# A change to a kernel

A Trainium2 kernel in raw Bass. Each change is traced through the code before it is run; then its result is given, and at the end why.

## The inputs

From the reference program:

~~~python
kernel_name = 'mk_adj_resnorm_d4_adj_r2_21c3e9'
~~~

The reference program's inputs, by name, type and shape:

~~~text
x: float32 [8192, 128]
adj: int32 [8192, 8192]
L0_gnn_a: float32 [256, 1]
L1_gnn_W_fc: float32 [128, 128]
L1_gnn_b_fc: float32 [128]
L1_gnn_w_att: float32 [256]
L1_gnn_b_att: float32 []
L2_gnn_W_w: float32 [128, 128]
L2_gnn_W_b: float32 [128]
L2_gnn_a: float32 [256, 1]
L3_gnn_W: float32 [128, 128]
L3_gnn_a: float32 [256, 1]
~~~

## The kernel

This version passes the check below. Parts that the changes do not touch are left out, as marked.

~~~python
from contextlib import ExitStack
import concourse.bass as bass
from concourse import mybir
P = 128
D = 128
TILES = 4
W = TILES * P
CHUNKS = 8
# ... lines 9 to 14 stand in the diff
AHEAD = 1
COMPARED = 2
SQUASHED = TILES - COMPARED
STEEP = 100.0
SLOPE = [0.01, None, 0.2, 0.2]
EPS = 1e-5
# ... lines 21 to 26 stand in the diff
AX = mybir.AxisListType
F32 = mybir.dt.float32
# ... lines 29 to 33 left out
class Chain:
    def __init__(self, engine, semaphore):
        self.engine, self.semaphore, self.at = engine, semaphore, 0
    def then(self, instruction):
        instruction.then_inc(self.semaphore, 1)
        self.at = self.at + 1
        self.engine.wait_ge(self.semaphore, self.at)
def gat4(nc, x, adj, a0, w1, b1, a1, w2, b2, a2, w3, a3, out):
    N = x.shape[0]
    NB = N // P
    S = NB // TILES
    PARTS = NB // PB
    NC = NB // 2
    TAIL = [6, 6, 6, 9]
    with ExitStack() as ctx:
        def sb(name, shape, dt, stack=ctx):
            return stack.enter_context(nc.sbuf_tensor(name, shape, dt))
        def sem(name):
            return ctx.enter_context(nc.semaphore(name))
        X = sb("X", [P, NB, D], F32)
        mask = sb("mask", [P, PARTS, TILES * PCOLS], U8)
        ident = sb("ident", [P, P], F32)
        ones = sb("ones", [P, P], F32)
        zeros = sb("zeros", [P, W], BF16)
        Wl = {1: sb("W1", [P, D], F32), 2: sb("W2", [P, D], F32), 3: sb("W3", [P, D], F32)}
# ... lines 59 to 61 left out
        bias_rows = {1: sb("bias1", [P, D], F32), 2: sb("bias2", [P, D], F32)}
# ... lines 63 to 74 left out
        tdiag = sb("tdiag", [P, P], F32)
        tmax = sb("tmax", [P, 1], F32)
        sbias = sb("sbias", [P, 1], F32)
        ccol = sb("ccol", [P, NB], F32)
        vcol = sb("vcol", [P, NB], F32)
        xsums = sb("xsums", [P, TILES, D], F32)
        xtot = sb("xtot", [P, 1], F32)
        xrows = sb("xrows", [P, P], F32)
        mean = sb("mean", [P, D], F32)
# ... lines 84 to 87 left out
        Z = sb("Z", [P, TILES, D], F32)
# ... lines 89 to 93 left out
        rstd = sb("rstd", [P, TILES], F32)
        shift = sb("shift", [P, TILES], F32)
# ... lines 96 to 104 stand in the diff
            bcols = sb("bcols", [P, P], F32, stack)
            adj_in = sb("adj_in", [P, TILES, PCOLS], I32, stack)
            bytes_in = sb("bytes_in", [P, TILES, PCOLS], U8, stack)
# ... lines 108 to 118 left out
        ps = ctx.enter_context(nc.psum_tensor("ps", [P, 8, 512], F32))
# ... lines 120 to 124 left out
        mask_saved = [sem(f"mask_saved{m}") for m in range(PARTS)]
        mask_loaded = [sem(f"mask_loaded{m}") for m in range(PARTS)]
# ... lines 127 to 129 left out
        half_made = sem("half_made")
# ... lines 131 to 134 left out
        arows_kept = sem("arows_kept")
        bias_scored = sem("bias_scored")
# ... lines 137 to 142 stand in the diff
        pair_made = sem("pair_made")
        pair_free = sem("pair_free")
# ... lines 145 to 162 left out
        tdiag_made = sem("tdiag_made")
        tparts_spread = sem("tparts_spread")
# ... lines 165 to 167 left out
        x_summed = sem("x_summed")
        xrows_made = sem("xrows_made")
        mean_summed = sem("mean_summed")
        mean_kept = sem("mean_kept")
        y_full_made = sem("y_full_made")
        y_raw_made = sem("y_raw_made")
# ... lines 174 to 179 stand in the diff
        w_made = sem("w_made")
        w_high_made = sem("w_high_made")
# ... lines 182 to 199 left out
        def sums0(slot):
            return ps[:, bass.ds(2 * slot, 2), :].rearrange("p k (t e) -> p (k t) e", t=2)
        def sumsT(slot):
            return ps[:, bass.ds(slot, 1), :].rearrange("p k i -> p (k i)")
        NAT = ps[:, 2:4, :].rearrange("p k (t e) -> p (k t) e", t=2)
        X_SUM = ps[:, 3, 0:1]
        T_SPREAD = ps[:, 5, 2 * P:3 * P]
        def mean_bank(l):
            return 4 if l else 3
        def mean_sums(l):
            return ps[:, mean_bank(l), 0:D] if l else ps[:, mean_bank(0), P:P + D]
        def mean_of(l):
            return ps[:, mean_bank(l), 0:D] if l else mean[:, :]
# ... lines 213 to 218 left out
        def w_sums(l, s):
            if l == 0:
                return ps[:, w_bank(s), :]
# ... lines 222 to 227 stand in the diff
            return (l - 1) * S + q
        block = ctx.enter_context(nc.Block())
        @block.sync
        def _(sp):
            def load_piece(s, m, t):
                g = s * PARTS + m
                if not (isinstance(g, int) and g == 0):
                    if t >= COMPARED:
                        if isinstance(g, int) and g == 1:
# ... lines 237 to 244 stand in the diff
                sp.dma_start(X[:, QB * xq * k:QB * xq * (k + 1), :].rearrange("p (c b) d -> p c (b d)", b=QB),
                             x_v[:, xq * k:xq * (k + 1), :]).then_inc(x_loaded[k], 16)
            for t in range(TILES):
                load_piece(0, 0, t)
            def superblock0(s, last):
                for m in range(PARTS):
                    for t in range(TILES):
                        if m + 1 < PARTS:
                            load_piece(s, m + 1, t)
                        elif not last:
                            load_piece(s + 1, 0, t)
                    sp.wait_ge(piece_kept, TILES * (s * PARTS + m + 1))
                    sp.sem_inc(sp_waited, 1)
                    sp.dma_start(scratch[s, m].bitcast(I32), words[:, m, :]).then_inc(mask_saved[m], 16)
# ... lines 259 to 262 left out
            def load_part(l, s, m):
                if l == 1 or (l == 2 and isinstance(s, int)):
                    sp.wait_ge(pair_made, ((l * S + s - 1) * PARTS + m + 1) * CHUNKS)
# ... lines 266 to 277 left out
        def _(pool):
            nc.gpsimd.memset(ident[:, :], 0.0).then_inc(ident_zeroed, 1)
# ... lines 280 to 283 left out
            pool.sem_inc(low_made, RING)
            def norm(l, s):
                pool.wait_ge(moments_made, 2 * (l * S + s + 1))
                nc.gpsimd.tensor_tensor(rstd[:, :], spread[:, :], power[:, :], ALU.pow).then_inc(rstd_made, 1)
                pool.wait_ge(rstd_made, l * S + s + 1)
                nc.gpsimd.tensor_tensor(shift[:, :], minus[:, :], rstd[:, :], ALU.mult).then_inc(norm_ready, 1)
            def low_w(n, columns):
                pool.wait_ge(w_high_made, n + 1)
                nc.gpsimd.tensor_tensor(w_low[:, columns], wcol[:, columns], w_high[:, columns].bitcast(F32),
                                        ALU.subtract).then_inc(w_low_made, 1)
            def add_new(l, s):
                n = l * S + s
                pool.wait_ge(x_new, n + 1)
                if not (isinstance(n, int) and n == 0):
# ... lines 298 to 304 stand in the diff
                pool.wait_ge(high_made, split_count(l, s, c + 1))
                nc.gpsimd.tensor_tensor(split_lo[:, c % RING, :], split[:, c % RING, :],
                                        split_hi[:, c % RING, :].bitcast(F32), ALU.subtract).then_inc(low_made, 1)
            def low_values(l, q):
                pool.wait_ge(y_high_made, y_count(l, q + 1))
                if l == 1:
                    b = slice(TILES * q, TILES * (q + 1))
                    nc.gpsimd.tensor_tensor(y1_r[:, b, 1, :], y1_raw[:, q % 2, :, :],
                                            y1_r[:, b, 0, :].bitcast(F32), ALU.subtract).then_inc(y_made, 1)
                else:
# ... lines 315 to 320 stand in the diff
                    if first and c % 2 == 1 and c // 2 + AHEAD < S:
                        low_values(l, c // 2 + AHEAD)
                    if c == 2 * CHUNKS - 1 and not first:
# ... lines 324 to 326 left out
            for l in range(LAYERS):
# ... lines 328 to 332 left out
                    for q in range(S if l == 1 else AHEAD):
                        low_values(l, q)
# ... lines 335 to 348 stand in the diff
                        add_new(l, s)
                else:
# ... lines 351 to 357 left out
        def _(act):
            act.sem_inc(x_kept, 16)
            act.dma_start(arows[0][:, :, :].rearrange("p h k -> p (h k)"),
                          a0.rearrange("(a k) -> a k", a=1).broadcast_to([P, 2 * D])).then_inc(scores_loaded, 16)
# ... lines 362 to 364 left out
            for l, w in ((1, w1), (2, w2), (3, w3)):
                act.dma_start(Wl[l][:, :], w).then_inc(consts_loaded, 16)
# ... lines 367 to 371 left out
            for l, w in ((1, w1), (2, w2), (3, w3)):
                act.dma_start(Wnat[l][:, 0:D], w[DL:D, :].broadcast_to([P, D])).then_inc(consts_loaded, 16)
# ... lines 374 to 383 stand in the diff
                if t == 0 and not (isinstance(s, int) and s == 0):
                    act.wait_ge(pair_made, ((s - 1) * PARTS + m + 1) * CHUNKS)
                    act.wait_ge(mask_saved[m], 16 * s)
                nc.scalar.activation(halves[:, m, t, :], ps[:, 4 + t, :].bitcast(U16), ACT.Copy)\
                    .then_inc(piece_kept, 1)
            def high_values(l, q):
# ... lines 390 to 398 left out
                    v = v.rearrange("p (c b) -> p c b", b=2)[:, :, 1]
                nc.scalar.activation(raw[:, q % 2, :, DL], v, ACT.Copy).then_inc(y_raw_made, 1)
# ... lines 401 to 407 stand in the diff
                    act.wait_ge(w_asked, s + 1)
                    act.sem_inc(act_waited, 1)
                    nc.scalar.activation(w, w, ACT.Exp, scale=1.0 - SLOPE[l]).then_inc(w_made, 1)
                    act.wait_ge(w_made, s + 1)
                    nc.scalar.activation(w_high[:, bass.ds(TILES * s, TILES)], w, ACT.Copy).then_inc(w_high_made, 1)
                if not (isinstance(n, int) and n == 0):
                    act.wait_ge(w_spread, n)
                act.sem_inc(act_waited, 1)
# ... lines 416 to 427 stand in the diff
                    act.wait_ge(pair_made, (s - 1) * NC)
                nc.scalar.activation(w_rows[:, bass.ds(s % 2, 1), :].rearrange("p a i -> p (a i)"),
                                     ps[:, w_bank(s), :], ACT.Copy).then_inc(w_kept, 1)
# ... lines 431 to 436 stand in the diff
                    if l:
                        nc.scalar.activation(wcol[:, :], wcol[:, :], ACT.Exp, scale=1.0 - SLOPE[l])\
                            .then_inc(w_made, 1)
                        act.wait_ge(w_made, S + l - 1)
                        nc.scalar.activation(w_high[:, :], wcol[:, :], ACT.Copy).then_inc(w_high_made, 1)
                nc.scalar.activation(vcol[:, :], vcol[:, :], ACT.Exp).then_inc(exps_made, 1)
                act.wait_ge(exps_made, l + 1)
# ... lines 444 to 459 stand in the diff
                for q in range(S if l == 1 else AHEAD):
                    high_values(l, q)
            def keep_sums(l, s):
                if l == 1:
                    act.wait_ge(pair_free, RING + (S + s + 1) * NC)
                else:
                    act.wait_ge(split_free, RING + split_count(l, s + 1, 0))
                nc.scalar.activation(aggr[:, :], sumsT(s % 2), ACT.Copy).then_inc(aggr_kept, 1)
# ... lines 468 to 470 left out
            def normalise(l, s):
                act.wait_ge(norm_ready, l * S + s + 1)
                if l < LAYERS - 1:
                    act.wait_ge(scored, (l + 1) * S + s)
                    if not (isinstance(s, int) and l * S + s == 0):
                        act.wait_ge(x_added, l * S + s)
                act.wait_ge(x_kept, 16 * (l * S + s + 1))
                for t in range(TILES):
                    last = nc.scalar.activation(Xnew[:, t, :], Z[:, t, :], ACT.Identity,
                                                bias=shift[:, t:t + 1], scale=rstd[:, t:t + 1])
                last.then_inc(x_new, 1)
                act.wait_ge(x_new, l * S + s + 1)
                if l < LAYERS - 1:
                    act.dma_start(X[:, bass.ds(TILES * s, TILES), :], Xnew[:, :, :]).then_inc(x_kept, 16)
# ... lines 485 to 510 stand in the diff
                if l == LAYERS - 1:
                    elu(s)
                normalise(l, s)
# ... lines 514 to 547 left out
                    tail(l, S - 1)
# ... lines 549 to 563 stand in the diff
                    last = pe.transpose(ps[:, 4 + t, c * P:(c + 1) * P],
                                        bytes32[:, t, c * P:(c + 1) * P], ident[:, :])
                last.then_inc(piece_turned, 1)
            pe.wait_ge(ident_made, 1)
            def make_constants():
                pe.wait_ge(consts_loaded, 16 * 12)
                pe.wait_ge(mean_kept, 1)
                for l in (1, 2, 3):
                    pe.transpose(ps[:, 2, 0:P], Wl[l][:, :], ident[:, :]).then_inc(w_turned, 1)
# ... lines 573 to 581 left out
                pe.matmul(ps[:, 2, 0:2], bcols[:, :], acol[2][:, :], start=True, stop=True)\
                    .then_inc(bias_scored, 1)
# ... lines 584 to 592 stand in the diff
                if l == 0 and not (isinstance(n, int) and n == 0):
                    pe.wait_ge(w_kept, n)
                if isinstance(n, int) and n == 0:
                    pe.wait_ge(ones_cast, 1)
                for part in range(2):
                    last = pe.matmul(w_sums(l, s), ones_r[:, :],
                                     w_diag[:, part, :, :].rearrange("p t i -> p (t i)"),
                                     start=part == 0, stop=part == 1)
                last.then_inc(w_spread, 1)
            def spread_tparts(l):
                pe.wait_ge(tdiag_made, l + 1)
                pe.matmul(T_SPREAD, ones[:, :], tdiag[:, :], start=True, stop=True).then_inc(tparts_spread, 1)
# ... lines 605 to 633 stand in the diff
                    pe.wait_ge(y0_made, 2)
                    pe.wait_ge(w_kept, 1)
            def superblock0(s, slot, first, last):
# ... lines 637 to 656 stand in the diff
                        if m == 3 and c == 0 and not last:
                            pe.wait_ge(w_kept, s + 2)
                        if c < TILES and (not end or not last):
                            turn_piece(s if not end else s + 1, (m + 1) % PARTS, c)
                        if m == 2 and c == CHUNKS - 1 and not last:
                            pe.wait_ge(piece_kept, TILES * (s * PARTS + 3) + 1)
                            spread_w(0, s + 1)
                if first:
                    pe.wait_ge(arows_kept, 3)
                    pe.wait_ge(bias_kept, 1)
            def natural_sums(l, s):
# ... lines 668 to 670 left out
                for t in range(TILES):
                    last = pe.matmul(NAT[:, t, 0:VC], aggr[:, t * P:(t + 1) * P], Wnat[l][:, :],
                                     start=t % 2 == 0, stop=True, skip_group_check=True)
                last.then_inc(rows_summed, 1)
            def superblock(l, s, first, last):
                to = sumsT(s % 2)
                for c in range(NC):
# ... lines 678 to 682 left out
                    if l == 1:
                        pe.wait_ge(pair_made, (S + s) * NC + c + 1)
                        for b in range(2):
                            for part in range(2):
                                mm = pe.matmul(to, y1_r[:, 2 * c + b, part, :], bits_r[:, c % RING, b, :],
                                               start=opens and b + part == 0, stop=ends and b + part == 2,
                                               skip_group_check=True)
                        mm.then_inc(pair_free, 1)
                    else:
                        pe.wait_ge(full_made, split_count(l, s, c + 1))
                        pe.matmul(to, y_full[:, c, :], full[:, c % RING, :], start=opens, stop=False,
                                  skip_group_check=True).then_inc(full_free, 1)
                        if first and c % 2 == 0:
                            pe.wait_ge(y_made, y_count(l, c // 2 + 1))
                        high, low = split_hi[:, c % RING, :], split_lo[:, c % RING, :]
# ... lines 698 to 701 left out
                        pe.matmul(to, y_split_r[:, c, 0, :], low, start=False, stop=ends,
                                  skip_group_check=True).then_inc(split_free, 1)
# ... lines 704 to 725 left out
        def _(dve):
            chain = Chain(dve, vec_step)
            nc.vector.memset(ones[:, :], 1.0).then_inc(fills_made, 1)
            nc.vector.memset(zeros[:, :], 0.0).then_inc(fills_made, 1)
            nc.vector.memset(half[:, :], -0.5 * STEEP).then_inc(half_made, 1)
            dve.wait_ge(fills_made, 1)
            nc.vector.tensor_copy(ones_r[:, :], ones[:, :]).then_inc(ones_cast, 1)
            def compare_piece(s, m, t):
                g = s * PARTS + m
                dve.wait_ge(adj_loaded[t], 16 * (g + 1))
# ... lines 736 to 742 stand in the diff
                for h in which or ((0, 1) if l in HAS_S else (1,)):
                    last = nc.vector.scalar_tensor_tensor(
                        (G, Z)[h][:, t, :], rows, 1.0, arows[l][:, h, :], ALU.mult, ALU.mult,
                        accum_out=scores[:, bass.ds(TILES * s + t, 1), h])
                if t == TILES - 1:
                    last.then_inc(scored, 1)
# ... lines 749 to 763 left out
            def make_constants():
                step = Chain(dve, const_step)
# ... lines 766 to 770 left out
                for l in bias_rows:
                    nc.vector.scalar_tensor_tensor(Wnat[l][:, 0:D], bias_rows[l][:, :], ident[:, DL:D],
                                                   Wnat[l][:, 0:D], ALU.mult, ALU.add).then_inc(wnat_made, 1)
                for l in (1, 2, 3):
# ... lines 775 to 777 left out
                    nc.vector.tensor_copy(WT[:, :], ps[:, 2, 0:P]).then_inc(w_turn_kept, 1)
# ... lines 779 to 786 left out
                nc.vector.tensor_copy(bdot[:, :], ps[:, 2, 0:2]).then_inc(bias_kept, 1)
# ... lines 788 to 790 left out
            def between(l):
                dve.wait_ge(scored, (l + 1) * S)
                chain.then(nc.vector.tensor_reduce(tpart[:, :], scores[:, :, 1], AX.X, ALU.max))
                dve.wait_ge(ident_made, 1)
                nc.vector.tensor_scalar(tdiag[:, :], ident[:, :], tpart[:, 0:1], None, ALU.mult)\
                    .then_inc(tdiag_made, 1)
                dve.wait_ge(tparts_spread, l + 1)
                chain.then(nc.vector.tensor_reduce(tmax[:, :], T_SPREAD, AX.X, ALU.max))
                chain.then(nc.vector.tensor_scalar(tcol[:, :], scores[:, :, 1], tmax[:, 0:1], None, ALU.subtract))
                if l != 1:
                    chain.then(nc.vector.tensor_scalar(ccol[:, :], tcol[:, :], -(1.0 - SLOPE[l]), CAP,
                                                       ALU.mult, ALU.min))
                    if l == 2:
                        chain.then(nc.vector.tensor_tensor(sbias[:, :], tmax[:, :], beta[:, :], ALU.add))
# ... lines 805 to 808 left out
                nc.vector.tensor_scalar(vcol[:, :], tcol[:, :], KAPPA, None, ALU.subtract)\
                    .then_inc(exponents_made, 1)
# ... lines 811 to 826 stand in the diff
                if l > 1:
                    v = vcol[:, :].rearrange("p (c b) -> p c b", b=2)
                    nc.vector.tensor_copy(y_full[:, :, DL], v[:, :, 0])
                    nc.vector.tensor_tensor(y_full[:, :, 0:DL],
# ... lines 831 to 836 stand in the diff
                for b in range(2):
                    if l < 2:
                        to, made = (pair, bits_r)[l][:, ring, b, :], pair_made
                    elif b == 0:
                        dve.wait_ge(full_free, split_count(l, s, CHUNKS * m) + c + 1)
                        to, made = full[:, ring, :], full_made
                    else:
                        dve.wait_ge(low_made, split_count(l, s, CHUNKS * m) + c + 1)
                        to, made = split[:, ring, :], split_made
                    k = 2 * c + b
                    bits = quads[:, m, :, bass.ds(k // QB, 1), :, k % QB].rearrange("p t c i -> p t (c i)")
                    weights = to.rearrange("p (t i) -> p t i", t=TILES)
                    if l == 1:
                        done = nc.vector.tensor_copy(weights, bits)
                    else:
                        rows = w_rows[:, slot, :] if l == 0 else ps[:, 6 + slot, :]
                        done = nc.vector.scalar_tensor_tensor(
                            weights, rows.rearrange("p (t i) -> p t i", t=TILES),
                            ccol[:, bass.ds(PB * m + c * 2 + b, 1)], bits, ALU.max, ALU.mult)
                    if b or l > 1:
                        done.then_inc(made, 1)
            def tail(l, s, slot, base):
                chain.at = base
# ... lines 860 to 866 stand in the diff
                chain.then(nc.vector.tensor_tensor(den[:, :], got[:, :, D], flag[:, :], ALU.add))
                chain.then(nc.vector.reciprocal(rinv[:, :], den[:, :]))
                yield
                dve.wait_ge(mean_summed if l else mean_kept, l + 1)
# ... lines 871 to 902 left out
                dve.sem_inc(dve_waited, 1)
# ... lines 904 to 907 left out
                nc.vector.tensor_scalar(minus[:, :], mv[:, :, 0], -1.0, None, ALU.mult).then_inc(moments_made, 1)
            def superblock(l, s, slot, first, last, base):
                for m in range(PARTS):
# ... lines 911 to 918 left out
                    if l == 0 and first and m == 0:
                        constants = make_constants()
# ... lines 921 to 927 stand in the diff
                            score_s(s + 1, c)
# ... lines 929 to 969 left out
~~~

## The check

Each version is built for the chip and then run in the instruction-level simulator with its race detector on. The run must end, and the outputs must be finite and agree with the reference within bounds. A version can fail by a data race, a semaphore race, a deadlock, NaN or inf, wrong values, a read of memory that it has not written, or a refusal by the build. The simulator fills memory that was never written with NaN and refuses most reads of bytes that still belong to an earlier tile.

## Change 1, to the kernel above

~~~diff
--- before.py
+++ after.py
@@ -9,6 +9,8 @@
 PB = 2 * CHUNKS
 PCOLS = PB * P
 RING = 8
+RING0 = 4
+SLOTS0 = 2
 QB = 4
 QUADS = PB // QB
 LAYERS = 4
@@ -21,6 +23,7 @@
 KAPPA = 8.0
 CAP = 78.0
 VC = D + 1
+VP = D + 2
 DL = D - 1
 ALU = mybir.AluOpType
 ACT = mybir.ActivationFunctionType
@@ -96,9 +99,12 @@
         Xnew = sb("Xnew", [P, TILES, D], F32)
         aggr = sb("aggr", [P, W], F32)
         with ExitStack() as stack:
-            pair = sb("pair", [P, RING, 2, W], F32, stack)
+            pair = sb("pair", [P, RING0, 2, W], F32, stack)
+            high0 = sb("high0", [P, SLOTS0, W], F32R, stack)
+            low0 = sb("low0", [P, SLOTS0, W], F32R, stack)
             w_rows = sb("w_rows", [P, 2, W], F32, stack)
-            y = sb("y", [P, NB, VC], F32, stack)
+            y0 = sb("y0", [P, 3 * NB // 4, VC], F32, stack)
+            y0_r = sb("y0_r", [P, NB // 4, 2, VP], F32R, stack)
             arows[0] = sb("arows0", [P, 2, D], F32, stack)
             avec = sb("avec", [P, 2, P], F32, stack)
             WT = sb("WT", [P, D], F32, stack)
@@ -137,6 +143,9 @@
         wnat_made = sem("wnat_made")
         piece_compared = sem("piece_compared")
         piece_first = sem("piece_first")
+        piece_early = sem("piece_early")
+        high0_made = sem("high0_made")
+        low0_made = sem("low0_made")
         piece_squashed = sem("piece_squashed")
         piece_turned = sem("piece_turned")
         piece_kept = sem("piece_kept")
@@ -174,6 +183,8 @@
         y_high_made = sem("y_high_made")
         y0_made = sem("y0_made")
         y0_more = sem("y0_more")
+        y0_high = sem("y0_high")
+        y0_low = sem("y0_low")
         y_made = sem("y_made")
         s_scored = sem("s_scored")
         w_asked = sem("w_asked")
@@ -222,6 +233,14 @@
             return ps[:, bass.ds(6 + s % 2, 1), :].rearrange("p a i -> p (a i)")
         def w_count(l, s):
             return s_before[l] + s
+        def is_split0(c, b):
+            return b == 1 and c % 2 == 1
+        def split0(m, c):
+            return m * QUADS + c // 2
+        def full0(m, k):
+            return 3 * (m * QUADS + k // QB) + k % QB
+        def split0_count(s, n):
+            return s * PARTS * QUADS + n
         def split_count(l, s, c):
             return ((l - 2) * S + s) * NC + c
         def y_count(l, q):
@@ -237,8 +256,10 @@
                             sp.wait_ge(piece_first, t - COMPARED + 1)
                         else:
                             sp.wait_ge(piece_squashed, (g - 2) * SQUASHED + t - COMPARED + 1)
+                    elif isinstance(g, int) and g == 1:
+                        sp.wait_ge(piece_early, t + 1)
                     else:
-                        sp.wait_ge(piece_compared, (g - 1) * COMPARED + t + 1)
+                        sp.wait_ge(piece_compared, (g - 2) * COMPARED + t + 1)
                 sp.dma_start(adj_in[:, t, :], adj_v[s, t, m]).then_inc(adj_loaded[t], 16)
             xq = NB // QB // 4
             for k in range(4):
@@ -298,7 +319,8 @@
                     pool.wait_ge(x_added, n)
                 nc.gpsimd.tensor_tensor(xsums[:, :, :], xsums[:, :, :], Xnew[:, :, :], ALU.add).then_inc(x_added, 1)
             def zero_sums(l):
-                pool.wait_ge(x_summed, l + 1)
+                if l:
+                    pool.wait_ge(x_summed, l)
                 nc.gpsimd.memset(xsums[:, :, :], 0.0).then_inc(xsums_zeroed, 1)
                 pool.wait_ge(xsums_zeroed, l + 1)
             def low_weights(l, s, c):
@@ -315,6 +337,21 @@
                     b = slice(2 * q, 2 * q + 2)
                     nc.gpsimd.tensor_tensor(y_split_r[:, b, 1, :], y_split_raw[:, q % 2, :, :],
                                             y_split_r[:, b, 0, :].bitcast(F32), ALU.subtract).then_inc(y_made, 1)
+            def low_weights0(s, m, j):
+                n = m * QUADS + j
+                pool.wait_ge(high0_made, split0_count(s, n + 1))
+                nc.gpsimd.tensor_tensor(low0[:, n % SLOTS0, :], pair[:, (2 * j + 1) % RING0, 1, :],
+                                        high0[:, n % SLOTS0, :].bitcast(F32), ALU.subtract).then_inc(low0_made, 1)
+            def superblock0(s, first, last):
+                for m in range(PARTS):
+                    for j in range(QUADS):
+                        low_weights0(s, m, j)
+                        if m == 0 and j == QUADS - 1 and not last:
+                            low_w(s + 1, bass.ds(TILES * (s + 1), TILES))
+                        if m == 1 and j == QUADS - 1 and not first:
+                            norm(0, s - 1)
+                        if m == 2 and j == 1 and not first:
+                            add_new(0, s - 1)
             def superblock(l, s, first):
                 for c in range(NC):
                     low_weights(l, s, c)
@@ -335,14 +372,12 @@
                 if l < LAYERS - 1:
                     zero_sums(l)
                 if l == 0:
-                    low_w(1, slice(TILES, 2 * TILES))
-                    with pool.Fori(0, S - 2) as s:
-                        low_w(s + 2, bass.ds(TILES * (s + 2), TILES))
-                        norm(l, s)
-                        add_new(l, s)
-                    for s in (S - 2, S - 1):
-                        norm(l, s)
-                        add_new(l, s)
+                    superblock0(0, True, False)
+                    with pool.Fori(1, S - 1) as s:
+                        superblock0(s, False, False)
+                    superblock0(S - 1, False, True)
+                    norm(l, S - 1)
+                    add_new(l, S - 1)
                 elif l == 1:
                     with pool.Fori(0, S) as s:
                         norm(l, s)
@@ -374,10 +409,11 @@
             def squash_piece(s, m, t):
                 g = s * PARTS + m
                 act.wait_ge(adj_loaded[t], 16 * (g + 1))
-                if not (isinstance(g, int) and g == 0):
+                early = isinstance(g, int) and g == 0
+                if not early:
                     act.wait_ge(piece_turned, TILES * (g - 1) + t + 1)
                 nc.scalar.activation(bytes_in[:, t, :], adj_in[:, t, :], ACT.Sigmoid, bias=half[:, :], scale=STEEP)\
-                    .then_inc(piece_squashed, 1)
+                    .then_inc(piece_early if early else piece_squashed, 1)
             def keep_piece(s, m, t):
                 n = (s * PARTS + m) * TILES + t
                 act.wait_ge(piece_turned, n + 1)
@@ -401,7 +437,7 @@
                 act.wait_ge(y_raw_made, y_count(l, q + 1))
                 to = y1_r[:, TILES * q:TILES * (q + 1), 0, :] if l == 1 else y_split_r[:, 2 * q:2 * q + 2, 0, :]
                 nc.scalar.activation(to, raw[:, q % 2, :, :], ACT.Copy).then_inc(y_high_made, 1)
-            def make_diag(l, s):
+            def high_diag(l, s):
                 n = w_count(l, s)
                 if l == 0:
                     w = wcol[:, bass.ds(TILES * s, TILES)]
@@ -416,12 +452,16 @@
                 for t in range(TILES):
                     nc.scalar.activation(w_diag[:, 0, t, :], ident[:, :], ACT.Identity,
                                          scale=wcol[:, bass.ds(TILES * s + t, 1)])
+            def low_diag(l, s):
                 act.wait_ge(w_low_made, s + 1 if l == 0 else S + l - 1)
                 act.sem_inc(act_waited, 1)
                 for t in range(TILES):
                     last = nc.scalar.activation(w_diag[:, 1, t, :], ident[:, :], ACT.Identity,
                                                 scale=w_low[:, bass.ds(TILES * s + t, 1)])
                 last.then_inc(diag_made, 1)
+            def make_diag(l, s):
+                high_diag(l, s)
+                low_diag(l, s)
             def keep_w(l, s):
                 act.wait_ge(w_spread, w_count(l, s) + 1)
                 if l == 0 and not (isinstance(s, int) and s < 2):
@@ -431,6 +471,12 @@
             def between(l):
                 if l:
                     act.wait_ge(x_kept, 16 * (l * S + 1))
+                else:
+                    act.wait_ge(half_made, 1)
+                    for t in range(COMPARED):
+                        squash_piece(0, 0, t)
+                    for t in range(COMPARED):
+                        keep_piece(0, 0, t)
                 act.wait_ge(exponents_made, l + 1)
                 if l != 1:
                     nc.scalar.activation(ccol[:, :], ccol[:, :], ACT.Exp)
@@ -444,16 +490,19 @@
                 if l in HAS_S:
                     make_diag(l, 0)
                 if l == 0:
-                    nc.scalar.activation(y[:, :, D], vcol[:, :], ACT.Copy).then_inc(y0_made, 1)
-                if l == 0:
-                    keep_w(l, 0)
-                if l == 0:
-                    act.wait_ge(half_made, 1)
-                    for t in range(TILES):
+                    for t in range(COMPARED, TILES):
                         keep_piece(0, 0, t)
-                if l == 0:
+                    keep_w(0, 0)
+                    v = vcol[:, :].rearrange("p (q b) -> p q b", b=QB)
+                    nc.scalar.activation(y0[:, :, D].rearrange("p (q b) -> p q b", b=QB - 1), v[:, :, 0:QB - 1],
+                                         ACT.Copy).then_inc(y0_made, 1)
+                    nc.scalar.activation(y0_r[:, :, 0, D:VP], v[:, :, QB - 1:QB].broadcast_to([P, NB // QB, VP - D]),
+                                         ACT.Copy)
+                    for j in range(QUADS):
+                        done = high_value0(0, j)
+                    done.then_inc(y0_high, 1)
                     act.wait_ge(mean_summed, 1)
-                    nc.scalar.activation(mean[:, :], mean_sums(0), ACT.Copy).then_inc(mean_kept, 1)
+                    nc.scalar.activation(mean[:, :], mean_sums(0), ACT.Copy, scale=1.0 / N).then_inc(mean_kept, 1)
                     for t in range(COMPARED, TILES):
                         squash_piece(0, 1, t)
                     return
@@ -485,26 +534,48 @@
                 else:
                     act.dma_start(out_v[s], Xnew[:, :, :].rearrange("p b d -> p (b d)"))\
                         .then_inc(x_kept, 16)
-            def values0(m):
-                for k in range(PB * m, PB * (m + 1)):
-                    done = nc.scalar.activation(y[:, k, 0:D], X[:, k, :], ACT.Identity, scale=vcol[:, k:k + 1])
-                done.then_inc(y0_more, 1)
+            def high_value0(m, j):
+                k = PB * m + QB * j + QB - 1
+                return nc.scalar.activation(y0_r[:, m * QUADS + j, 0, 0:D], X[:, k, :], ACT.Identity,
+                                            scale=vcol[:, k:k + 1])
+            def values0(m, j):
+                for b in range(QB - 1):
+                    k = PB * m + QB * j + b
+                    nc.scalar.activation(y0[:, full0(m, QB * j + b), 0:D], X[:, k, :], ACT.Identity,
+                                         scale=vcol[:, k:k + 1])
+                high_value0(m, j).then_inc(y0_more, 1)
+            def high_weights0(s, m, c):
+                n = split0(m, c)
+                act.wait_ge(pair_made, s * NC + CHUNKS * m + c + 1)
+                nc.scalar.activation(high0[:, n % SLOTS0, :], pair[:, c % RING0, 1, :], ACT.Copy)\
+                    .then_inc(high0_made, 1)
             def superblock0(s, first, last):
+                if first:
+                    high_weights0(s, 0, 1)
                 for m in range(PARTS):
-                    if first and m + 1 < PARTS:
-                        values0(m + 1)
-                    if m + 1 < PARTS or not last:
-                        for t in range(TILES):
-                            keep_piece(s if m + 1 < PARTS else s + 1, (m + 1) % PARTS, t)
-                    if m + 2 < PARTS or not last:
-                        for t in range(COMPARED, TILES):
+                    end = m == PARTS - 1
+                    for t in range(TILES):
+                        if t in (1, 3):
+                            high_weights0(s, m, t + 2)
+                        if not end or not last:
+                            keep_piece(s if not end else s + 1, (m + 1) % PARTS, t)
+                        if first and not end:
+                            values0(m + 1, t)
+                    for t in range(COMPARED, TILES):
+                        if t == TILES - 1:
+                            high_weights0(s, m, CHUNKS - 1)
+                        if m + 2 < PARTS or not last:
                             squash_piece(s if m + 2 < PARTS else s + 1, (m + 2) % PARTS, t)
-                    if m == 1 and not last:
-                        make_diag(0, s + 1)
+                    if m == 0 and not last:
+                        high_diag(0, s + 1)
+                    if not end or not last:
+                        high_weights0(s if not end else s + 1, (m + 1) % PARTS, 1)
+                    if m == 0 and not last:
+                        low_diag(0, s + 1)
+                    if m == 1 and not first:
+                        normalise(0, s - 1)
                     if m == 2 and not last:
                         keep_w(0, s + 1)
-                    if m == 1 and not first:
-                        normalise(0, s - 1)
             def tail(l, s):
                 if l:
                     keep_sums(l, s)
@@ -549,15 +620,17 @@
             act.wait_ge(x_kept, 16 * (LAYERS * S + 1))
         @block.tensor
         def _(pe):
-            pe.sem_inc(pair_free, RING)
+            pe.sem_inc(pair_free, RING0)
             def turn_piece(s, m, t):
                 g = s * PARTS + m
                 if t >= COMPARED and isinstance(g, int) and g == 0:
                     pe.wait_ge(piece_first, t - COMPARED + 1)
                 elif t >= COMPARED:
                     pe.wait_ge(piece_squashed, (g - 1) * SQUASHED + t - COMPARED + 1)
+                elif isinstance(g, int) and g == 0:
+                    pe.wait_ge(piece_early, t + 1)
                 else:
-                    pe.wait_ge(piece_compared, g * COMPARED + t + 1)
+                    pe.wait_ge(piece_compared, (g - 1) * COMPARED + t + 1)
                 if not (isinstance(g, int) and g == 0):
                     pe.wait_ge(piece_kept, (g - 1) * TILES + t + 1)
                 for c in range(QUADS):
@@ -584,9 +657,9 @@
             def sum_input(k):
                 pe.wait_ge(x_loaded[k], 16)
                 for b in range(PB * k, PB * (k + 1)):
-                    last = pe.matmul(X_SUM, X[:, b, :], ones[:, 0:1], start=b == 0, stop=b == NB - 1)
+                    last = pe.matmul(mean_sums(0), ones[:, :], X[:, b, :], start=b == 0, stop=b == NB - 1)
                 if k == PARTS - 1:
-                    last.then_inc(x_summed, 1)
+                    last.then_inc(mean_summed, 1)
             def spread_w(l, s):
                 n = w_count(l, s)
                 pe.wait_ge(diag_made, n + 1)
@@ -605,29 +678,30 @@
             def between(l):
                 if l == 0:
                     pe.wait_ge(fills_made, 2)
-                    sum_input(0)
-                    sum_input(1)
+                    for k in range(4):
+                        sum_input(k)
+                    for t in range(COMPARED):
+                        turn_piece(0, 0, t)
                     spread_tparts(0)
-                    sum_input(2)
+                    for t in range(COMPARED, TILES):
+                        turn_piece(0, 0, t)
                     spread_w(0, 0)
-                    sum_input(3)
-                    for t in range(TILES):
-                        turn_piece(0, 0, t)
                 else:
                     if l == 1:
                         pe.wait_ge(piece_kept, TILES * PARTS * S)
                     spread_tparts(l)
+                    if l == 1:
+                        pe.sem_inc(pair_free, RING - RING0)
                     pe.wait_ge(x_added, l * S)
                     for t in range(TILES):
                         last = pe.matmul(X_SUM, xsums[:, t, :], ones[:, 0:1], start=t == 0, stop=t == TILES - 1)
                     last.then_inc(x_summed, 1)
-                pe.wait_ge(xrows_made, l + 1)
-                of_mean = pe.matmul(mean_sums(l), xrows[:, :], Wl[l][:, :] if l else ident[:, :],
-                                    start=True, stop=l not in bias_rows)
-                if l in bias_rows:
-                    of_mean = pe.matmul(mean_sums(l), ident[:, :], bias_rows[l][:, :],
-                                        start=False, stop=True)
-                of_mean.then_inc(mean_summed, 1)
+                    pe.wait_ge(xrows_made, l)
+                    of_mean = pe.matmul(mean_sums(l), xrows[:, :], Wl[l][:, :], start=True, stop=l not in bias_rows)
+                    if l in bias_rows:
+                        of_mean = pe.matmul(mean_sums(l), ident[:, :], bias_rows[l][:, :],
+                                            start=False, stop=True)
+                    of_mean.then_inc(mean_summed, 1)
                 if l > 1:
                     spread_w(l, 0)
                 if l == 0:
@@ -637,20 +711,36 @@
                 if not (isinstance(s, int) and s < 2):
                     pe.wait_ge(scored, S + s - 1)
                 for k in range(2):
-                    pe.matmul(sums0(slot)[:, 2 * k:2 * k + 2, 0:VC], zeros[:, 0:P], zeros[:, 0:2 * VC],
+                    pe.matmul(sums0(slot)[:, 2 * k:2 * k + 2, 0:VP], zeros[:, 0:P], zeros[:, 0:2 * VP],
                               start=True, stop=False, skip_group_check=True)
                 constants = make_constants() if first else None
                 for m in range(PARTS):
                     end = m == PARTS - 1
                     if first and m:
-                        pe.wait_ge(y0_more, m)
+                        pe.wait_ge(y0_more, QUADS * m)
                     for c in range(CHUNKS):
                         pe.wait_ge(pair_made, s * NC + CHUNKS * m + c + 1)
+                        closes = end and c == CHUNKS - 1
                         for b in range(2):
-                            for t in range(TILES):
-                                mm = pe.matmul(sums0(slot)[:, t, 0:VC], pair[:, c % RING, b, t * P:(t + 1) * P],
-                                               y[:, PB * m + 2 * c + b, :], start=False,
-                                               stop=end and c == CHUNKS - 1 and b == 1, skip_group_check=True)
+                            if is_split0(c, b):
+                                n = split0(m, c)
+                                high, low = high0[:, n % SLOTS0, :], low0[:, n % SLOTS0, :]
+                                if first and c == 1:
+                                    pe.wait_ge(y0_low, m + 1)
+                                pe.wait_ge(high0_made, split0_count(s, n + 1))
+                                for t in range(TILES):
+                                    for part in range(2):
+                                        pe.matmul(sums0(slot)[:, t, 0:VP], high[:, t * P:(t + 1) * P],
+                                                  y0_r[:, n, part, :], start=False, stop=False, skip_group_check=True)
+                                pe.wait_ge(low0_made, split0_count(s, n + 1))
+                                for t in range(TILES):
+                                    mm = pe.matmul(sums0(slot)[:, t, 0:VP], low[:, t * P:(t + 1) * P],
+                                                   y0_r[:, n, 0, :], start=False, stop=closes, skip_group_check=True)
+                            else:
+                                for t in range(TILES):
+                                    mm = pe.matmul(sums0(slot)[:, t, 0:VC], pair[:, c % RING0, b, t * P:(t + 1) * P],
+                                                   y0[:, full0(m, 2 * c + b), :], start=False, stop=False,
+                                                   skip_group_check=True)
                         mm.then_inc(pair_free, 1)
                         if first and CHUNKS * m + c in (4, 10, 16, 22):
                             next(constants, None)
@@ -736,7 +826,7 @@
                 if not (isinstance(g, int) and g == 0):
                     dve.wait_ge(piece_turned, (g - 1) * TILES + t + 1)
                 nc.vector.tensor_scalar(bytes_in[:, t, :], adj_in[:, t, :], 0.0, None, ALU.is_gt)\
-                    .then_inc(piece_compared if t < COMPARED else piece_first, 1)
+                    .then_inc(piece_first if isinstance(g, int) and g == 0 else piece_compared, 1)
             def score_rows(l, s, t, rows, which=None):
                 if t == 0 and not (isinstance(s, int) and s == 0 and l == 0):
                     dve.wait_ge(scored, l * S + s)
@@ -811,16 +901,19 @@
                 if l == 0:
                     for t in range(TILES):
                         score_s(0, t)
+                    for t in range(COMPARED, TILES):
+                        compare_piece(0, 0, t)
                     dve.wait_ge(exps_made, 1)
-                    nc.vector.tensor_tensor(y[:, 0:PB, 0:D], X[:, 0:PB, :],
-                                            vcol[:, 0:PB].rearrange("p (q a) -> p q a", a=1).broadcast_to([P, PB, D]),
-                                            ALU.mult).then_inc(y0_made, 1)
-                    for t in range(TILES):
-                        compare_piece(0, 0, t)
-                dve.wait_ge(x_summed, l + 1)
+                    k, f = slice(0, PB), slice(0, 3 * QUADS)
+                    nc.vector.tensor_tensor(
+                        y0[:, f, 0:D].rearrange("p (q b) d -> p q b d", b=QB - 1),
+                        X[:, k, :].rearrange("p (q b) d -> p q b d", b=QB)[:, :, 0:QB - 1, :],
+                        vcol[:, k].rearrange("p (q b a) -> p q b a", b=QB, a=1)[:, :, 0:QB - 1, :]
+                        .broadcast_to([P, QUADS, QB - 1, D]), ALU.mult).then_inc(y0_made, 1)
+                    return
+                dve.wait_ge(x_summed, l)
                 chain.then(nc.vector.tensor_copy(xtot[:, :], X_SUM))
-                if l:
-                    dve.wait_ge(mean_summed, l)
+                dve.wait_ge(mean_summed, l)
                 nc.vector.tensor_scalar(xrows[:, :], ones[:, :], xtot[:, 0:1], 1.0 / N, ALU.mult, ALU.mult)\
                     .then_inc(xrows_made, 1)
                 dve.wait_ge(exps_made, l + 1)
@@ -831,6 +924,20 @@
                                             X[:, :, :].rearrange("p (c b) d -> p c b d", b=2)[:, :, 0, 0:DL],
                                             v[:, :, 0:1].broadcast_to([P, NC, DL]), ALU.mult)\
                         .then_inc(y_full_made, 1)
+            def low_values0(m):
+                if m:
+                    dve.wait_ge(y0_more, QUADS * m)
+                else:
+                    dve.wait_ge(y0_high, 1)
+                    nc.vector.tensor_tensor(y0_r[:, :, 1, D:VP],
+                                            vcol[:, :].rearrange("p (q b) -> p q b", b=QB)[:, :, QB - 1:QB]
+                                            .broadcast_to([P, NB // QB, VP - D]),
+                                            y0_r[:, :, 0, D:VP].bitcast(F32), ALU.subtract)
+                for j in range(QUADS):
+                    k, n = PB * m + QB * j + QB - 1, m * QUADS + j
+                    done = nc.vector.scalar_tensor_tensor(y0_r[:, n, 1, 0:D], X[:, k, :], vcol[:, k:k + 1],
+                                                          y0_r[:, n, 0, 0:D].bitcast(F32), ALU.mult, ALU.subtract)
+                done.then_inc(y0_low, 1)
             def step(l, s, slot, m, c, ring):
                 if l < 2:
                     dve.wait_ge(pair_free, (l * S + s) * NC + CHUNKS * m + c + 1)
@@ -860,7 +967,7 @@
                 old = X[:, bass.ds(TILES * s, TILES), :]
                 got = natural(l, slot)
                 if l == 0:
-                    dve.wait_ge(pair_free, RING + (s + 1) * NC)
+                    dve.wait_ge(pair_free, RING0 + (s + 1) * NC)
                 else:
                     dve.wait_ge(rows_summed, (l - 1) * S + s + 1)
                 chain.then(nc.vector.tensor_scalar(flag[:, :], got[:, :, D], 0.0, None, ALU.is_equal))
@@ -921,7 +1028,11 @@
                     for c in range(CHUNKS):
                         if l == 0 and c < COMPARED and (m + 1 < PARTS or not last):
                             compare_piece(s if m + 1 < PARTS else s + 1, (m + 1) % PARTS, c)
-                        step(l, s, slot, m, c, c % RING)
+                        step(l, s, slot, m, c, c % (RING if l else RING0))
+                        if l == 0 and first and m == 0 and c == 1:
+                            low_values0(0)
+                        if l == 0 and first and m + 1 < PARTS and c == CHUNKS - 1:
+                            low_values0(m + 1)
                         if l == 0 and first and CHUNKS * m + c in (8, 14, 20, 26):
                             next(constants, None)
                         if l == 0 and m == 0 and c < TILES and not last:
~~~

### Trace

1. The hunks, in order.
 - Constants: `RING0 = 4`, `SLOTS0 = 2`, `VP = D + 2` = 130.
 - SBUF: `pair` shrinks to 4 slots; `y` becomes `y0` and `y0_r`; `high0` and `low0` are new.
 - Semaphores: `piece_early`, `high0_made`, `low0_made`, `y0_high`, `y0_low`. New index helpers.
 - SP: `load_piece` takes `piece_early` for g = 1, t < 2, and `g - 2` afterwards.
 - Pool: `zero_sums(0)` loses its wait; `low_weights0` and `superblock0` are new.
 - ACT: `squash_piece(0,0,t)` for t < 2; the diag builder is split; `between(0)` keeps pieces 0 and 1 early and scales the mean; values and weights get high parts.
 - PE: `RING0` credits; `sum_input` writes `mean_sums(0)` (bank 3); `between(0)` is reordered around `turn_piece` (banks 4 to 7) and `spread_tparts` (bank 5); superblock0 gets split products.
 - DVE: g = 0 pieces go to `piece_first`; `between(0)` returns early; `low_values0` is new.

2. Space. The printed layout fits NB = 64 (four x pieces, PARTS = 4). Old `pair` + `y`: 32768 + 33024 = 65792 bytes. New: 16384 + 4096 + 4096 + 48·129·4 = 24768 + 16·2·130·4 = 16640, in all 65984. The growth is 192 bytes, too small to decide anything.

3. Piece semaphores. For g = 0, ACT increments `piece_early` to 2 and DVE, with `compare_piece(0, 0, t)` for t = 2, 3, increments `piece_first` to 2. From g = 1 DVE increments `piece_compared` for t = 0, 1. PE waits `(g - 1) * COMPARED + t + 1`: g = 1, t = 0 gives 1; g = 5, t = 1 gives 10. SP, loading g = 2, waits 1 and 2, the g = 1 uses of those bytes. These counts agree.

4. The mean. `pe.matmul(mean_sums(0), ones[:, :], X[:, b, :], ...)` sums over partitions and, by accumulation, over b; every row holds the total, and `scale=1.0 / N` makes it the mean. `mean_summed` reaches 1 once at k = 3. For l = 1 PE waits `xrows_made` ≥ 1, and DVE's first xrows raises it to 1. `zero_sums(1)` waits `x_summed` ≥ 1, which follows the layer-1 reading of `xsums`. Closed by `pe.wait_ge(xrows_made, l)` and `pool.wait_ge(x_summed, l)`.

5. PE `between(0)`, by hand. After the four sums:
 `for t in range(COMPARED): turn_piece(0, 0, t)`
 `spread_tparts(0)`
 turn_piece(0,0,0) waits `piece_early` ≥ 1 and transposes four 128-column blocks into `ps[:, 4, 0:512]`. turn_piece(0,0,1) waits `piece_early` ≥ 2 and fills `ps[:, 5, 0:512]`; `piece_turned` becomes 2. Next, `spread_tparts(0)` is `pe.wait_ge(tdiag_made, l + 1)` and then a matmul with start=True into `T_SPREAD = ps[:, 5, 2 * P:3 * P]`, columns 256 to 383 of bank 5. That lies inside what turn_piece(0,0,1) has just written.
 Question: has piece 1 been copied out of bank 5 by then?

6. The copy is ACT's `keep_piece(0, 0, 1)`: `act.wait_ge(piece_turned, n + 1)` with n + 1 = 2, then an activation from `ps[:, 4 + t, :]`, all of bank 5, raising `piece_kept` to 2. PE does not wait on `piece_kept` there: `turn_piece` does so only for g > 0, and `spread_tparts` waits on `tdiag_made` alone.
 Could `tdiag_made` carry the order? DVE raises it after `dve.wait_ge(scored, (l + 1) * S)`, `tpart` and `ident_made`. `scored` is raised by DVE's own scoring of X with `arows[0]`. DVE's compares of g = 0 come after `tdiag`, and have no wait on `piece_turned`. Some scoring lines are left out, but none is in the diff, and in the version before ACT's first keep came after `exponents_made`, which DVE raises after `tdiag`. A left-out DVE wait before `tdiag` for that keep would have deadlocked the passing code. So no edge runs from the keep to `tdiag_made`.

7. The earlier order was safe. `spread_tparts(0)` came before every `turn_piece`, and turn_piece(0,0,1) waited on `piece_compared`, which DVE raised after reading `T_SPREAD`. For layer 1, `pe.wait_ge(piece_kept, TILES * PARTS * S)` guards the same bank; the new layer-0 order has no counterpart. The bank is also shared at run time: the Trainium skill's PSUM page says TensorE writing and ScalarE reading one bank and quadrant at once is a collision that hardware does not arbitrate. Here the bytes themselves overlap too: a late ACT read would put `T_SPREAD` bytes into the mask. This is an unordered write after read.

8. `spread_w(0,0)` after the turns. `diag_made` comes from `low_diag`, which ACT issues after keeping pieces 0 and 1. `w_bank` is left out; if it is bank 4, as the wait on the first keep before later `spread_w` calls suggests, the order holds through `diag_made`. That edge comes after `spread_tparts`, so it does not help step 6.

9. The four-slot pair ring. Chunk c writes slot c % 4 after `pair_free` ≥ c + 1; with 4 credits, chunk c - 4 is consumed. For c = 5, n = 2, slot 0 of `high0` was used by c = 1. ACT waits `pair_made` ≥ 6, hence chunk 1's last matmul is done. `low0` follows through `high0_made`. Pool reads `pair[:, (2 * j + 1) % RING0, 1, :]` before PE's `low0_made` wait and its `pair_free`. Closed. At layer 1, `pe.sem_inc(pair_free, RING - RING0)` restores the count for `RING`.

10. First-superblock progress. DVE makes chunks 0 and 1, then waits `y0_high`, which ACT raises in `between(0)` without needing chunks. PE at c = 1 waits `y0_low` ≥ 1, then `high0_made` ≥ 1, given by ACT's opening `high_weights0(0, 0, 1)`. ACT's keep of piece (1,0) needs PE's turn after c = 0. For m = 1, `y0_more` ≥ 4 follows four `values0(1, t)`, the last after chunk 5's high weights, before DVE's wait at c = 7. No cycle appears.

11. Operands. `sums0` tiles have 256 columns, so VP = 130 fits; two make 260 columns of `zeros`, under 512. Columns D and D + 1 of `y0_r` are filled in both parts (ACT, then DVE) before `y0_low`. The new DVE views have at most three free dimensions; nothing printed forbids them.

12. Weighing: the step 5 to 7 fault is structural, in the prologue, on every schedule: PE overwrites columns 256 to 383 of PSUM bank 5 while ACT's read of them has no ordering edge to that write. A race detector should meet it before any output is compared. The forecast is a data race in PSUM.

Verdict before the run: it fails with a data race (chance of passing: 7 in 100).

### Result

The version failed with a data race.

~~~text
PsumBankConflict: PSUM bank conflict (core 0): Activation READ(ps) and the earlier PE WRITE(ps) both use PSUM bank 5, partitions 0-31, and nothing orders them: the earlier instruction is PE instruction #73 and engine Activation is only synchronized with PE instructions through #72.
Prior Instruction I-3320 :  PE Matmult wait:S[tdiag_made]>=1 out=[dt.float32@ps_set+2816:[[4096, 128], [1, 128]]] in=[dt.float32@tdiag_set:[[128, 128], [1, 128]], dt.float32@ones_set:[[128, 128], [1, 128]]] start_tensor_calc=True stop_tensor_calc=True tile_size=(128, 128) tile_position=(0, 0)  update:S[tparts_spread]++1
Current Instruction I-1267 : ACT Activation wait:S[piece_turned]>=2 out=[dt.uint16@mask_set+1024:[[16384, 128], [1, 1024]]] in=[dt.uint16@ps_set+5120:[[8192, 128], [1, 1024]], 0, 1, 0] func=ActivationFunctionType.Copy  update:S[piece_kept]++1
~~~

## Trying a fix

Steps 5 to 7 found this fault. PE matmul I-3320, instruction #73, writes `T_SPREAD` in bank 5 after waiting only on `tdiag_made`; Activation I-1267, the keep of piece 1, reads that bank after `piece_turned` >= 2. PE needs `piece_kept` >= 2 first.

~~~diff
--- before.py
+++ after.py
@@ -683,4 +683,5 @@
                     for t in range(COMPARED):
                         turn_piece(0, 0, t)
+                    pe.wait_ge(piece_kept, COMPARED)
                     spread_tparts(0)
                     for t in range(COMPARED, TILES):
~~~

ACT keeps pieces 0 and 1 before it waits on `exponents_made`, and each keep needs only PE turns issued before the new wait, so no cycle appears. The matmul then follows both reads, and DVE's read of `T_SPREAD` follows the matmul. Pieces 2 and 3 use banks 6 and 7. The risk left is a second fault in the large change, such as the left-out `w_bank` or the DVE chain base, which this race hid. Chance of passing: 77 in 100.

The patched version passed the check.

The pass confirms that `pe.wait_ge(piece_kept, COMPARED)` closes the race without a deadlock; the patched version was not run on a chip. It cures the fault and keeps the early turns. It gives up the overlap of ACT's copy of piece 1 with the spread. Turning piece 1 after the spread instead would need a PE wait for DVE's read of `T_SPREAD` before that turn; ACT's keep of piece 1 could stay where it is, since the printed DVE lines up to that read wait on nothing that ACT raises after the keep. The forecast's risks, `w_bank` and the chain base, rested on left-out lines.

## Why change 1 failed

The deciding rule is the message's and the Trainium skill's PSUM page's: two engines' accesses to one bank and quadrant need an order. Before the change, the spread preceded every turn, and the turn waited on `piece_compared`, raised after DVE read `T_SPREAD`. The result on a chip could be wrong in at least two ways. If the two accesses met in time, a TensorE write and a ScalarE read of one bank and quadrant raise an error and the read mostly gets wrong data. If ACT's read merely came late, it would copy spread values from columns 256 to 383 into the mask.

The trace in hindsight. The forecast was right. Steps 5 and 6 decided it, and the message names exactly their pair. Step 6 leaned on left-out scoring lines, bridged by a deadlock argument about the earlier passing order; step 8 guessed at `w_bank`, which is not printed. The patched version adds one wait and nothing else, so the checker accepts the piece counts, the mean, the four-slot ring and the first-superblock progress of steps 3, 4, 9 and 10, and the build accepts step 2's space and step 11's operands. The trace named no second fault, and the run showed none.

To carry over. When matmuls or transposes are moved earlier on the tensor queue, list for each PSUM bank and quadrant they write the neighbouring reads and writes by other engines, and the wait or chain of waits that orders each against the moved instruction, even where they were safe in the old order.
